# Stage A residual add (x2) for batches 0 to 2 moved from the Pool engine to the Vector engine; Pool schedule tables trimmed to match

A Trainium2 kernel in raw Bass, reviewed for correctness before it was run.

## The reference

~~~python
import numpy as np
import jax
import jax.numpy as jnp
def _softmax(x, axis=-1):
    return jax.nn.softmax(x, axis=axis)
def _gelu(x):
    return jax.nn.gelu(x, approximate=True)
def _silu(x):
    return jax.nn.silu(x)
def _sigmoid(x):
    return jax.nn.sigmoid(x)
def _layernorm(x, axis=-1, eps=1e-05):
    m = jnp.mean(x, axis=axis, keepdims=True)
    v = jnp.var(x, axis=axis, keepdims=True)
    return (x - m) / jnp.sqrt(v + eps)
def _scatter_add(tgt, idx, src, axis=0):
    return tgt.at[idx].add(src)
def _segment_sum(src, seg, n):
    return jax.ops.segment_sum(src, seg, n)
kernel_name = 'mk_flamingo_gated_d1_seqx_r4_ce8df3'
def setup_inputs(seed: int=0):
    np.random.seed(seed)
    _w = jnp.asarray
    def _rec_inputs():
        import jax
        import jax.numpy as jnp
        _rk = jax.random.key(seed)
        x = 4.136e-05 + 0.9999 * jax.random.normal(jax.random.fold_in(_rk, 1), (4, 512, 512), jnp.float32)
        _lenS = 512 - jax.random.randint(jax.random.fold_in(_rk, 7), (4,), 0, max(1, 512 // 4) + 1, jnp.int32)
        _lenS2 = 512 - jax.random.randint(jax.random.fold_in(_rk, 8), (4,), 0, max(1, 512 // 4) + 1, jnp.int32)
        _ctx_1024P = jax.random.normal(jax.random.fold_in(_rk, 11), (4, 16, 256), jnp.float32)
        _ctx_1024c = jax.random.dirichlet(jax.random.fold_in(_rk, 511), 0.3 * jnp.ones((16,), jnp.float32), (4, 512))
        _ctx_1024t = jnp.einsum('bsk,bkd->bsd', _ctx_1024c, _ctx_1024P)
        _ctx_1024t = _ctx_1024t * jax.lax.rsqrt(jnp.mean(jnp.square(_ctx_1024t)) + 1e-12) * 0.953939
        ctx_1024 = -0.000292821 + 1.00034 * (_ctx_1024t + 0.3 * jax.random.normal(jax.random.fold_in(_rk, 611), (4, 512, 256), jnp.float32))
        _g = jax.random.normal(jax.random.fold_in(_rk, 9001), (2, 1), jnp.float32)
        _g = jnp.sign(_g) * jnp.maximum(jnp.abs(_g), 1.0) + (_g == 0) * 1.0
        g_xattn = _g[0]
        g_ffn = _g[1]
        return (x, ctx_1024, g_xattn, g_ffn)
    x, ctx_1024, g_xattn, g_ffn = _rec_inputs()
    def _L0_xattn_setup():
        import jax, jax.numpy as jnp
        import numpy as np
        import math
        B, L, DM = (2, 512, 256)
        DS, DC, EXP = (16, 4, 2)
        DI = EXP * DM
        DR = math.ceil(DM / 16)
        DT_MIN, DT_MAX, DT_FLOOR = (0.001, 0.1, 0.0001)
        def _ssm_forward(hidden_states, z, in_proj_w, conv_w, conv_b, x_proj_w, dt_proj_w, dt_proj_b, A_log, D):
            b = hidden_states.shape[0]
            x = jnp.einsum('ed,bld->bel', in_proj_w, hidden_states)
            xp = jnp.pad(x, ((0, 0), (0, 0), (DC - 1, 0)))
            xc = jax.lax.conv_general_dilated(xp, conv_w[:, None, :], window_strides=(1,), padding='VALID', dimension_numbers=('NCH', 'OIH', 'NCH'), feature_group_count=DI)
            u = jax.nn.silu(xc + conv_b[None, :, None])
            x_dbl = jnp.einsum('ke,bel->bkl', x_proj_w, u)
            dt_lo = x_dbl[:, :DR]
            Bm = x_dbl[:, DR:DR + DS]
            Cm = x_dbl[:, DR + DS:]
            delta = jax.nn.softplus(jnp.einsum('er,brl->bel', dt_proj_w, dt_lo) + dt_proj_b[None, :, None])
            A = -jnp.exp(A_log)
            def step(state, xs):
                d_t, B_t, C_t, u_t = xs
                dA = jnp.exp(d_t[..., None] * A)
                state = state * dA + (d_t * u_t)[..., None] * B_t[:, None, :]
                y_t = jnp.einsum('ben,bn->be', state, C_t)
                return (state, y_t)
            xs = (jnp.moveaxis(delta, -1, 0), jnp.moveaxis(Bm, -1, 0), jnp.moveaxis(Cm, -1, 0), jnp.moveaxis(u, -1, 0))
            state0 = jnp.zeros((b, DI, DS), delta.dtype)
            _, ys = jax.lax.scan(step, state0, xs)
            y = jnp.moveaxis(ys, 0, -1)
            y = y + D[None, :, None] * u
            y = y * jax.nn.silu(z)
            return jnp.swapaxes(y, 1, 2)
        key = jax.random.key(seed)
        ks = jax.random.split(key, 8)
        hidden_states = jax.random.normal(ks[0], (B, L, DM), jnp.float32)
        z = jax.random.normal(ks[1], (B, DI, L), jnp.float32)
        in_proj_w = jax.random.normal(ks[2], (DI, DM), jnp.float32) * DM ** (-0.5)
        conv_w = jax.random.normal(ks[3], (DI, DC), jnp.float32) * DC ** (-0.5)
        conv_b = jnp.zeros((DI,), jnp.float32)
        x_proj_w = jax.random.normal(ks[4], (DR + 2 * DS, DI), jnp.float32) * DI ** (-0.5)
        dt_std = DR ** (-0.5)
        dt_proj_w = jax.random.uniform(ks[5], (DI, DR), jnp.float32, -dt_std, dt_std)
        dt = jnp.exp(jax.random.uniform(ks[6], (DI,), jnp.float32) * (math.log(DT_MAX) - math.log(DT_MIN)) + math.log(DT_MIN))
        dt = jnp.clip(dt, DT_FLOOR)
        dt_proj_b = dt + jnp.log(-jnp.expm1(-dt))
        A_log = jnp.log(jnp.broadcast_to(jnp.arange(1, DS + 1, dtype=jnp.float32), (DI, DS)))
        D = jnp.ones((DI,), jnp.float32)
        return dict(hidden_states=hidden_states, z=z, in_proj_w=in_proj_w, conv_w=conv_w, conv_b=conv_b, x_proj_w=x_proj_w, dt_proj_w=dt_proj_w, dt_proj_b=dt_proj_b, A_log=A_log, D=D)
    _L0_xattn_all = _L0_xattn_setup()
    _L0_xattn_in = {k: v for k, v in _L0_xattn_all.items() if k in ('in_proj_w', 'conv_w', 'conv_b', 'x_proj_w', 'dt_proj_w', 'dt_proj_b', 'A_log', 'D')}
    del _L0_xattn_all
    def _L0_ffn_setup():
        import jax, jax.numpy as jnp
        import numpy as np
        from jax import lax
        H = 512
        I = 352
        E = 16
        TOP_K = 6
        IS = 2 * I
        def _swiglu(x, w13_, w2_):
            gu = x @ w13_.T
            g, u = jnp.split(gu, 2, axis=-1)
            return jax.nn.silu(g) * u @ w2_.T
        key = jax.random.key(seed)
        ks = jax.random.split(key, 6)
        return {'hidden_states': jax.random.normal(ks[0], (1, 512, H), jnp.float32), 'gate_w': jax.random.normal(ks[1], (E, H), jnp.float32) * 0.02, 'w13': jax.random.normal(ks[2], (E, 2 * I, H), jnp.float32) * 0.02, 'w2': jax.random.normal(ks[3], (E, H, I), jnp.float32) * 0.02, 'sw13': jax.random.normal(ks[4], (2 * IS, H), jnp.float32) * 0.02, 'sw2': jax.random.normal(ks[5], (H, IS), jnp.float32) * 0.02}
    _L0_ffn_all = _L0_ffn_setup()
    _L0_ffn_in = {k: v for k, v in _L0_ffn_all.items() if k in ('gate_w', 'w13', 'w2', 'sw13', 'sw2')}
    del _L0_ffn_all
    return {'x': x, 'ctx_1024': ctx_1024, 'g_xattn': g_xattn, 'g_ffn': g_ffn, 'L0_xattn_in_proj_w': _L0_xattn_in['in_proj_w'], 'L0_xattn_conv_w': _L0_xattn_in['conv_w'], 'L0_xattn_conv_b': _L0_xattn_in['conv_b'], 'L0_xattn_x_proj_w': _L0_xattn_in['x_proj_w'], 'L0_xattn_dt_proj_w': _L0_xattn_in['dt_proj_w'], 'L0_xattn_dt_proj_b': _L0_xattn_in['dt_proj_b'], 'L0_xattn_A_log': _L0_xattn_in['A_log'], 'L0_xattn_D': _L0_xattn_in['D'], 'L0_ffn_gate_w': _L0_ffn_in['gate_w'], 'L0_ffn_w13': _L0_ffn_in['w13'], 'L0_ffn_w2': _L0_ffn_in['w2'], 'L0_ffn_sw13': _L0_ffn_in['sw13'], 'L0_ffn_sw2': _L0_ffn_in['sw2']}
def reference(x, ctx_1024, g_xattn, g_ffn, L0_xattn_in_proj_w, L0_xattn_conv_w, L0_xattn_conv_b, L0_xattn_x_proj_w, L0_xattn_dt_proj_w, L0_xattn_dt_proj_b, L0_xattn_A_log, L0_xattn_D, L0_ffn_gate_w, L0_ffn_w13, L0_ffn_w2, L0_ffn_sw13, L0_ffn_sw2):
    import jax
    import jax.numpy as jnp
    def _L0_xattn_ref(hidden_states, z, in_proj_w, conv_w, conv_b, x_proj_w, dt_proj_w, dt_proj_b, A_log, D):
        import jax, jax.numpy as jnp
        import numpy as np
        import math
        B, L, DM = (2, 512, 256)
        DS, DC, EXP = (16, 4, 2)
        DI = EXP * DM
        DR = math.ceil(DM / 16)
        DT_MIN, DT_MAX, DT_FLOOR = (0.001, 0.1, 0.0001)
        def _ssm_forward(hidden_states, z, in_proj_w, conv_w, conv_b, x_proj_w, dt_proj_w, dt_proj_b, A_log, D):
            b = hidden_states.shape[0]
            x = jnp.einsum('ed,bld->bel', in_proj_w, hidden_states)
            xp = jnp.pad(x, ((0, 0), (0, 0), (DC - 1, 0)))
            xc = jax.lax.conv_general_dilated(xp, conv_w[:, None, :], window_strides=(1,), padding='VALID', dimension_numbers=('NCH', 'OIH', 'NCH'), feature_group_count=DI)
            u = jax.nn.silu(xc + conv_b[None, :, None])
            x_dbl = jnp.einsum('ke,bel->bkl', x_proj_w, u)
            dt_lo = x_dbl[:, :DR]
            Bm = x_dbl[:, DR:DR + DS]
            Cm = x_dbl[:, DR + DS:]
            delta = jax.nn.softplus(jnp.einsum('er,brl->bel', dt_proj_w, dt_lo) + dt_proj_b[None, :, None])
            A = -jnp.exp(A_log)
            def step(state, xs):
                d_t, B_t, C_t, u_t = xs
                dA = jnp.exp(d_t[..., None] * A)
                state = state * dA + (d_t * u_t)[..., None] * B_t[:, None, :]
                y_t = jnp.einsum('ben,bn->be', state, C_t)
                return (state, y_t)
            xs = (jnp.moveaxis(delta, -1, 0), jnp.moveaxis(Bm, -1, 0), jnp.moveaxis(Cm, -1, 0), jnp.moveaxis(u, -1, 0))
            state0 = jnp.zeros((b, DI, DS), delta.dtype)
            _, ys = jax.lax.scan(step, state0, xs)
            y = jnp.moveaxis(ys, 0, -1)
            y = y + D[None, :, None] * u
            y = y * jax.nn.silu(z)
            return jnp.swapaxes(y, 1, 2)
        return _ssm_forward(hidden_states, z, in_proj_w, conv_w, conv_b, x_proj_w, dt_proj_w, dt_proj_b, A_log, D)
    def _L0_ffn_ref(hidden_states, gate_w, w13, w2, sw13, sw2):
        import jax, jax.numpy as jnp
        import numpy as np
        from jax import lax
        H = 512
        I = 352
        E = 16
        TOP_K = 6
        IS = 2 * I
        def _swiglu(x, w13_, w2_):
            gu = x @ w13_.T
            g, u = jnp.split(gu, 2, axis=-1)
            return jax.nn.silu(g) * u @ w2_.T
        B, S, Hd = hidden_states.shape
        x = hidden_states.reshape(-1, Hd)
        T = x.shape[0]
        scores = jax.nn.softmax(x @ gate_w.T, axis=-1)
        topk_w, topk_ids = lax.top_k(scores, TOP_K)
        topk_w = topk_w / (topk_w.sum(-1, keepdims=True) + 1e-20)
        combine = jnp.einsum('tk,tke->te', topk_w, jax.nn.one_hot(topk_ids, E, dtype=topk_w.dtype))
        def body(acc, ew):
            w13_e, w2_e, c_e = ew
            y = _swiglu(x, w13_e, w2_e)
            return (acc + c_e[:, None] * y, None)
        out, _ = lax.scan(body, jnp.zeros_like(x), (w13, w2, combine.T))
        out = out + _swiglu(x, sw13, sw2)
        return out.reshape(B, S, Hd)
    x = x + jnp.tanh(g_xattn[0]) * _L0_xattn_ref(ctx_1024, _layernorm(x, axis=-1), L0_xattn_in_proj_w, L0_xattn_conv_w, L0_xattn_conv_b, L0_xattn_x_proj_w, L0_xattn_dt_proj_w, L0_xattn_dt_proj_b, L0_xattn_A_log, L0_xattn_D)
    x = x + jnp.tanh(g_ffn[0]) * _L0_ffn_ref(_layernorm(x, axis=-1), L0_ffn_gate_w, L0_ffn_w13, L0_ffn_w2, L0_ffn_sw13, L0_ffn_sw2)
    return x
_drawn_inputs = setup_inputs
def setup_inputs(seed=0):
    import zlib
    import numpy as np
    out = dict(_drawn_inputs(seed))
    spreads = {'L0_xattn_conv_b': (0.0, 0.28), 'L0_xattn_D': (1.0, 0.2)}
    factors = {'L0_xattn_dt_proj_w': 6.688,
     'L0_xattn_dt_proj_b': 2.936,
     'L0_ffn_gate_w': 4.422,
     'L0_ffn_w13': 3.558,
     'L0_ffn_w2': 3.566}
    for name, (base, spread) in spreads.items():
        noise = np.random.default_rng([zlib.crc32(name.encode()), seed]).standard_normal(out[name].shape)
        drawn = base * np.exp(spread * noise) if base else spread * noise
        out[name] = jnp.asarray(drawn.astype(out[name].dtype))
    for name, factor in factors.items():
        out[name] = (out[name] * factor).astype(out[name].dtype)
    return out
~~~

## The kernel before

This version passed the check below.

Parts that the change does not touch are left out, as marked.

~~~python
from contextlib import ExitStack
import concourse.bass as bass
from concourse import mybir
F32 = mybir.dt.float32
F32R = mybir.dt.float32r
I32 = mybir.dt.int32
U32 = mybir.dt.uint32
ALU = mybir.AluOpType
ACT = mybir.ActivationFunctionType
AX = mybir.AxisListType
P = 128
NB, L, H = 4, 512, 512
DM, DI, DS, DR, DC = 256, 512, 16, 16, 4
J = DI // P
TC = L // P
COPIED = TC // 2
KC = DM // P
E, TOPK, I = 16, 6, 352
NX = E + 2
HK = H // P
IP = 384
IK = IP // P
WCOLS = HK * 2 * I + IK * H
W2AT = HK * 2 * I
ROW = H + NX + 2
TOKENS = NB * L
TT = TOKENS // P
NS = 2 * TT
ROUTED = TOPK * TT + E
TILES = NS + ROUTED
NT = TILES + 8
NR = E * TT + 16
HALF = TT // 2
SHARE = WCOLS // 2
PEELED = NS - 1
AHEAD = 5
FIRST_ROWS = {NS - 3: (NS, NS + 1), NS - 2: (NS + 2,), NS - 1: (NS + 3, NS + 4)}
EARLY = 4
PIECES = 8
EXP_AND_LN = "natural_log_exp_and_others"
SILU_AND_TANH = "silu_and_others"
DTP, BP, CP, XP = 0, 32, 64, 80
LN_EPS = 1e-5
PE_LEAD = {0: [("inproj", "pre", 0), ("inproj", "pre", 1), ("inproj", "pre", 2), ("inproj", "pre", 3), ("xproj", "pre", 0), ("xproj2", "pre", 0), ("inproj", "next", 0), ("dt", "pre", 0), ("dt", "pre", 1), ("dt", "pre", 2), ("dt", "pre", 3), ("bt", "pre", 0), ("dut", "pre", 0), ("dut", "pre", 1), ("dut", "pre", 2), ("dut", "pre", 3)]}
PE_FIRST = {3: [("inproj", "pre", 1)], 7: [("inproj", "pre", 2)], 11: [("inproj", "pre", 3)], 15: [("xproj", "pre", 0)], 19: [("xproj2", "pre", 0)],
# ... lines 46 to 48 left out
PE_SECOND = {3: [("xproj", "pre", 0), ("xproj2", "pre", 0)], 7: [("dt", "pre", 0), ("dt", "pre", 1)], 11: [("dt", "pre", 2)], 15: [("dt", "pre", 3)],
# ... lines 50 to 53 left out
PE_THIRD = {3: [("xproj", "pre", 0), ("xproj2", "pre", 0)], 7: [("dt", "pre", 0)], 11: [("dt", "pre", 1), ("dt", "pre", 2)],
# ... lines 55 to 57 left out
PE_LAST = {19: [("xlt", "epi", 0), ("xlt", "epi", 1)], 31: [("xlt", "epi", 2)], 35: [("xlt", "epi", 3)],
           43: [("szt", "own", 0), ("gate", "epi", 0), ("szt", "own", 1), ("gate2", "epi", 0)], 47: [("szt", "own", 2)], 55: [("szt", "own", 3)]}
ACT_LEAD = {0: [("inproj", "pre", 0), ("inproj", "pre", 1), ("inproj", "pre", 2), ("inproj", "pre", 3), ("silu", "pre", 0), ("setup", "pre", 0), ("xproj", "pre", 0), ("inproj", "next", 0), ("decay", "pre", 0), ("softplus", "pre", 0), ("decay", "pre", 1), ("softplus", "pre", 1), ("decay", "pre", 2), ("softplus", "pre", 2), ("decay", "pre", 3), ("softplus", "pre", 3), ("bt", "pre", 0), ("dut", "pre", 0), ("dut", "pre", 1), ("dut", "pre", 2), ("dut", "pre", 3)]}
ACT_FIRST = {3: [("rstd", "both", 0)], 7: [("inproj", "pre", 1)], 11: [("inproj", "pre", 2)],
# ... lines 62 to 67 left out
ACT_SECOND = {11: [("xproj", "pre", 0)], 15: [("decay", "pre", 0)], 19: [("decay", "pre", 1)], 23: [("decay", "pre", 2), ("softplus", "pre", 0)],
# ... lines 69 to 72 left out
              59: [("dut", "pre", 2), ("szt", "own", 0)],
              63: [("szt", "own", 1), ("szt", "own", 2), ("szt", "own", 3), ("dut", "pre", 3), ("gate", "epi", 0)]}
ACT_THIRD = {7: [("xproj", "pre", 0)], 11: [("decay", "pre", 0)], 19: [("decay", "pre", 1), ("softplus", "pre", 0)],
             23: [("decay", "pre", 2), ("softplus", "pre", 1)], 31: [("rstd", "both", 0), ("norm", "epi", 0)],
             43: [("decay", "pre", 3), ("bt", "pre", 0), ("softplus", "pre", 2), ("xlt", "epi", 0)],
             47: [("xlt", "epi", 1), ("softplus", "pre", 3), ("xlt", "epi", 2), ("xlt", "epi", 3)],
             51: [("dut", "pre", 0), ("siluz", "own", 0), ("table", "own", 0)], 55: [("szt", "own", 0)], 59: [("dut", "pre", 1)],
             63: [("szt", "own", 1), ("gate", "epi", 0), ("dut", "pre", 2), ("szt", "own", 2), ("dut", "pre", 3), ("szt", "own", 3)]}
ACT_LAST = {19: [("rstd", "both", 0)], 23: [("norm", "epi", 0)], 26: [("high", "last", 0)], 27: [("xlt", "epi", 0), ("xlt", "epi", 1)],
            28: [("high", "last", 1)], 30: [("high", "last", 2)], 32: [("high", "last", 3)], 34: [("high", "last", 4)], 36: [("high", "last", 5)],
            38: [("high", "last", 6)], 39: [("xlt", "epi", 2), ("xlt", "epi", 3)], 40: [("high", "last", 7)],
            43: [("siluz", "own", 0), ("table", "own", 0), ("szt", "own", 0)], 47: [("szt", "own", 1)], 55: [("szt", "own", 2)],
            59: [("szt", "own", 3), ("gate", "epi", 0)]}
DVE_LEAD = {0: [("inproj", "pre", 0), ("inproj", "pre", 1), ("inproj", "pre", 2), ("inproj", "pre", 3), ("dskm", "pre", 0), ("inproj", "next", 0), ("setup", "pre", 0), ("excess", "pre", 0), ("raise", "pre", 0), ("delta", "pre", 0), ("du", "pre", 0), ("excess", "pre", 1), ("raise", "pre", 1), ("delta", "pre", 1), ("du", "pre", 1), ("excess", "pre", 2), ("raise", "pre", 2), ("delta", "pre", 2), ("du", "pre", 2), ("excess", "pre", 3), ("raise", "pre", 3), ("delta", "pre", 3), ("du", "pre", 3), ("stats", "pre", 0)]}
DVE_FIRST = {3: [("nmr", "both", 0)], 7: [("inproj", "pre", 1)], 11: [("inproj", "pre", 2)], 15: [("inproj", "pre", 3)], 23: [("excess", "pre", 0)],
             31: [("delta", "pre", 0)], 35: [("excess", "pre", 1), ("excess", "pre", 2)], 39: [("inproj", "next", 0), ("inproj", "next", 1)],
             43: [("delta", "pre", 1), ("excess", "pre", 3)], 51: [("inproj", "next", 2), ("inproj", "next", 3), ("delta", "pre", 2)],
             55: [("delta", "pre", 3)], 59: [("stats", "pre", 0)]}
DVE_SECOND = {3: [("y", "epi", 0)], 15: [("excess", "pre", 0), ("x2", "epi", 0), ("x2", "epi", 1)], 19: [("excess", "pre", 1)],
              27: [("x2", "epi", 2), ("x2", "epi", 3), ("stats2", "epi", 0), ("inproj", "next", 0)], 31: [("nmr", "both", 0)],
              35: [("delta", "pre", 0), ("inproj", "next", 1)], 39: [("delta", "pre", 1), ("inproj", "next", 2), ("excess", "pre", 2)],
              47: [("inproj", "next", 3)], 51: [("delta", "pre", 2), ("excess", "pre", 3), ("gate", "epi", 0)], 55: [("delta", "pre", 3)],
              59: [("stats", "pre", 0)]}
DVE_THIRD = {3: [("y", "epi", 0)], 7: [("x2", "epi", 0)], 11: [("x2", "epi", 1), ("excess", "pre", 0)], 15: [("x2", "epi", 2), ("x2", "epi", 3)],
             19: [("excess", "pre", 1), ("stats2", "epi", 0)], 23: [("excess", "pre", 2), ("delta", "pre", 0)], 27: [("nmr", "both", 0)],
             35: [("gate", "late", 1), ("gate", "late", 2)], 39: [("delta", "pre", 1), ("excess", "pre", 3)],
             43: [("gate", "late", 3), ("gate", "late", 4), ("delta", "pre", 2), ("gate", "epi", 0)], 51: [("delta", "pre", 3)],
             59: [("stats", "pre", 0)]}
DVE_LAST = {3: [("y", "epi", 0)], 7: [("x2", "epi", 0)], 11: [("x2", "epi", 1)],
            15: [("x2", "epi", 2), ("x2", "epi", 3), ("stats2", "epi", 0), ("nmr", "both", 0)], 35: [("gate", "late", 1), ("gate", "late", 2)],
            43: [("gate", "late", 3), ("gate", "late", 4), ("gate", "epi", 0)]}
POOL_LEAD = {}
POOL_FIRST = {23: [("delta", "pre", 0)], 35: [("du", "pre", 0), ("delta", "pre", 1)], 39: [("delta", "pre", 2)], 47: [("du", "pre", 1)],
              51: [("du", "pre", 2), ("delta", "pre", 3)], 55: [("du", "pre", 3)]}
POOL_SECOND = {3: [("x2", "epi", 0)], 11: [("x2", "epi", 1), ("x2", "epi", 2)], 15: [("x2", "epi", 3)], 27: [("delta", "pre", 0)],
               35: [("delta", "pre", 1)], 39: [("du", "pre", 0), ("delta", "pre", 2)], 43: [("du", "pre", 1)],
               51: [("delta", "pre", 3), ("du", "pre", 2)], 55: [("du", "pre", 3)]}
POOL_THIRD = {3: [("x2", "epi", 0), ("x2", "epi", 1)], 7: [("x2", "epi", 2), ("x2", "epi", 3)], 19: [("delta", "pre", 0)], 27: [("delta", "pre", 1)],
              35: [("delta", "pre", 2), ("du", "pre", 0)], 39: [("du", "pre", 1)], 43: [("delta", "pre", 3), ("du", "pre", 2)], 55: [("du", "pre", 3)]}
POOL_LAST = {3: [("x2", "epi", 0)], 7: [("x2", "epi", 1)], 11: [("x2", "epi", 2), ("x2", "epi", 3)], 33: [("low", "last", 0)], 36: [("low", "last", 1)],
             39: [("low", "last", 2)], 42: [("low", "last", 3)], 45: [("low", "last", 4)], 48: [("low", "last", 5)], 51: [("low", "last", 6)],
             54: [("low", "last", 7)]}
SP_LEAD = {0: [("load", "next", 0), ("xrow", "pre", 0), ("xproj", "pre", 0)]}
SP_FIRST = {0: [("load", "next", 0)], 24: [("xrow", "pre", 0)], 28: [("xproj", "pre", 0)]}
SP_SECOND = {0: [("load", "next", 0)], 8: [("xproj", "pre", 0)], 12: [("x2", "epi", 0)], 28: [("rows", "epi", 0), ("xrow", "pre", 0)], 55: [("turned",
             "epi", 0)]}
SP_THIRD = {8: [("xproj", "pre", 0)], 12: [("x2", "epi", 0)], 28: [("rows", "epi", 0), ("xrow", "pre", 0)], 48: [("weights", "late", 0)], 51:
            [("turned", "epi", 0)]}
SP_LAST = {12: [("x2", "epi", 0)], 24: [("rows", "epi", 0)], 36: [("weights", "late", 0)], 43: [("turned", "epi", 0)]}
DVE_AFTER_A = {1: [("x2", 0), ("x2", 1)], 2: [("place", 0)], 3: [("nmr", 0), ("match", 1)], 5: [("gate2", 2)], 6: [("gate2", 4)],
               7: [("low", 5)], 8: [("low", 7)], 9: [("gate3", 1)], 10: [("gate3", 3)], 12: [("rank", 4)], 13: [("place", 3), ("match", 4)], 14: [("match", 6)],
               15: [("count", 1)], 19: [("tiles", 2)], 20: [("fill", 1)]}
DVE_AFTER_MUL = {0: [("rank", 2)], 1: [("x2", 2), ("x2", 3), ("stats2", 0)], 2: [("place", 1), ("match", 0)], 3: [("match", 2), ("match", 3)], 4: [("gate2", 1)],
                 5: [("gate2", 3)], 6: [("low", 4)], 7: [("low", 6)], 8: [("gate3", 0)], 9: [("gate3", 2)], 10: [("gate3", 4)], 11: [("rank", 3)],
                 12: [("place", 2)], 13: [("match", 5)], 14: [("match", 7), ("count", 0)], 15: [("experts", 0)], 16: [("experts", 1)],
                 17: [("tiles", 0)], 18: [("tiles", 1)], 19: [("fill", 0)], 21: [("low", 8)], 22: [("low", 9)], 23: [("low", 10)], 24: [("low", 11)]}
ACT_AFTER_A = {4: [("xlt", 0), ("norm", 2)], 5: [("xlt", 1), ("high", 4)], 6: [("xlt", 2)], 7: [("xlt", 3)],
               17: [("high", 8)], 18: [("high", 9)], 19: [("high", 10)], 20: [("high", 11)]}
ACT_AFTER_Y = {2: [("rstd", 0)], 3: [("norm", 0), ("norm", 1)], 4: [("norm", 3)], 5: [("high", 5)], 6: [("high", 6)], 7: [("high", 7)],
               8: [("exp", 3)], TT - 3: [("fetch", 2)]}
PE_AFTER_TURN = {4: [("xlt", 0)], 8: [("gate", 2), ("gate", 3)], 11: [("count", 1)]}
PE_AFTER_DOWN = {4: [("xlt", 1)], 5: [("xlt", 2)], 6: [("xlt", 3)], 7: [("gate", 0), ("gate", 1)]}
LISTS_LATE = 2
ENDING = 2
def by_run(lead, first, second, third, last):
    return {-1: lead, 0: first, 1: second, 2: third, 3: last}
PE_WORK = by_run(PE_LEAD, PE_FIRST, PE_SECOND, PE_THIRD, PE_LAST)
ACT_WORK = by_run(ACT_LEAD, ACT_FIRST, ACT_SECOND, ACT_THIRD, ACT_LAST)
DVE_WORK = by_run(DVE_LEAD, DVE_FIRST, DVE_SECOND, DVE_THIRD, DVE_LAST)
POOL_WORK = by_run(POOL_LEAD, POOL_FIRST, POOL_SECOND, POOL_THIRD, POOL_LAST)
SP_WORK = by_run(SP_LEAD, SP_FIRST, SP_SECOND, SP_THIRD, SP_LAST)
def batch_steps(work, b):
    out = []
    for at in range(DS * J):
        if b >= 0:
            out.append(("step", b, at))
        for kind, whose, i in work[b].get(at, ()):
            q = {"pre": b + 1, "next": b + 2, "epi": b - 1, "late": b - 2, "end": b - 1, "last": b, "own": b, "both": b}[whose]
# ... lines 151 to 153 left out
def bank_order():
    out = {}
    for b in range(-1, NB):
        for kind, q, i in batch_steps(PE_WORK, b):
            if kind not in ("step", "gate2", "xproj2"):
                out[kind, i, q] = len(out)
    return out
ORDER = bank_order()
ENDS = ((len(ORDER) + 1) // 2, len(ORDER) // 2)
def use(kind, i, q):
    return ORDER[kind, i, q] % 2, ORDER[kind, i, q] // 2
def stage_a(eng, work, handlers, between=None):
    def run(b):
        for kind, q, i in batch_steps(work, b):
# ... lines 168 to 174 left out
def mamba_moe(nc, x, ctxT, g_x, g_f, inT, convw, convb, xpT, dtwT, dtb, alog, dvec,
              gateT, wall, ident_d, iota_d, tri_d, ones_d, reset_d, steps_d, tile_d, ids_d, trash_d, out):
    rows_d = nc.dram_tensor("token_rows", (TOKENS + P, ROW), F32, kind="Internal").ap()
    list_d = nc.dram_tensor("token_lists", (P * NR, 1), I32, kind="Internal").ap()
    turned_d = nc.dram_tensor("token_rows_turned", (TT, P, H), F32, kind="Internal").ap()
    turned_v = turned_d.rearrange("(b c) p m -> b p c m", c=TC)
    c_d = nc.dram_tensor("c_rows", (NB, DS, L), F32, kind="Internal").ap()
# ... lines 182 to 185 left out
    with ExitStack() as ctx:
        def alloc(stack, name, shape, dt=F32):
            return stack.enter_context(nc.sbuf_tensor(name, shape, dt))
        def sem(name):
            return ctx.enter_context(nc.semaphore(name))
        banks = [ctx.enter_context(nc.psum_tensor(f"bank{i}", [P, 512], F32)) for i in range(8)]
# ... lines 192 to 238 left out
        szT = alloc(mem, "szT", [P, TC, H])
        delta, duT, u = (delta0, delta1), (duT0, duT1), (u0, u1)
        iota16 = alloc(mem, "iota16", [P, DS])
        cw = alloc(mem, "cw", [P, J, DC])
# ... lines 243 to 254 left out
        zero = alloc(mem, "zero", [P, ROW])
        xrow = alloc(mem, "xrow", [P, 2, TC, H])
        sz = xt[:, :, 0:L]
        bst = alloc(mem, "bst", [P, TC, 6])
# ... lines 259 to 263 left out
        nmr2 = alloc(mem, "nmr2", [P, TC])
        du = alloc(mem, "du", [P, J, L])
        y = du
        btn = alloc(mem, "btn", [P, TC, DS])
        btc = alloc(mem, "btc", [P, TC, DS])
# ... lines 269 to 349 left out
        summed = sem("summed")
        y_done = sem("y_done")
        szt_done = sem("szt_done")
        dskm_done = sem("dskm_done")
        x2_done = sem("x2_done")
        xadd_done = sem("xadd_done")
        bag2_done = sem("bag2_done")
        rstd2_done = sem("rstd2_done")
# ... lines 358 to 398 left out
        GATE_STEPS = 15
        N_LEAD = 2
        N_WARM = 4
        N_CONST = 10
        N_PLAN = 7
# ... lines 404 to 438 left out
        def _(sp):
# ... lines 440 to 459 left out
            def xrow_(q, _):
                if not (isinstance(q, int) and q < 2):
                    apart(sp, base_stored, 16 * (q - 1), "sp")
                    apart(sp, norm_done, TC * (q - 1), "sp")
                sp.dma_start(xrow[:, bass.ds(q % 2, 1)].rearrange("p a c h -> p (a c) h"),
                             x_rows[bass.ds(q, 1)].rearrange("a p c h -> p (a c) h")).then_inc(xrow_in, 16)
            def xproj(q, _):
# ... lines 467 to 469 left out
            def c_row(b, n):
# ... lines 471 to 474 left out
                sp.dma_start(crow[:, n % 4, :], src.partition_broadcast(P)).then_inc(crow_in[n % 4], 16)
            def step(b, at):
                n, j = divmod(at, J)
                if j:
# ... lines 479 to 488 left out
                if b == NB - 1 and n == DS - 1:
                    bank, m = use("szt", 3, b)
                    sp.wait_ge(full[bank], m + 1)
                    for t in range(4):
                        x_load(t)
            def x2(b, _):
                apart(sp, xadd_done, TC * (b + 1), "sp")
                sp.dma_start(out_v[bass.ds(b, 1)].rearrange("a p c h -> p (a c) h"), xrow[:, bass.ds(b % 2, 1)].rearrange("p a c h -> p (a c) h")).then_inc(base_stored, 16)
            def rows(b, _):
                sp.wait_ge(norm_done, TC * (b + 1))
# ... lines 499 to 518 left out
            def x_load(t):
# ... lines 520 to 522 left out
                sp.dma_start(xt[:, t % 4, 0:H], turned_d[t % TT]).then_inc(loaded[t % 4], 16)
            stage_a(sp, SP_WORK, {"load": load, "xrow": xrow_, "xproj": xproj, "step": step, "x2": x2, "rows": rows, "turned": turned_, "weights": weights}, first_rows)
            x2(NB - 1, 0)
            for t in range(4, 10):
                x_load(t)
# ... lines 528 to 544 left out
        def _(act):
# ... lines 546 to 588 left out
            def siluz(b, _):
# ... lines 590 to 593 left out
                for j in range(J):
                    nc.scalar.activation(sz[:, j, :], xrow[:, bass.ds(b % 2, 1), j, :].rearrange("p a t -> p (a t)"),
                                         ACT.Silu, bias=nmr[:, j:j + 1], scale=rstd[:, j:j + 1]).then_inc(siluz_done, 1)
            def xproj(q, _):
# ... lines 598 to 604 left out
            def decay(q, j):
# ... lines 606 to 608 left out
                act.wait_ge(full[bank], m + 1)
                nc.scalar.activation(delta[q % 2][:, j, :], of_first("dt", j, q)[:], ACT.Relu, bias=dtbias[:, j:j + 1]).then_inc(floor_done, 1)
                nc.scalar.activation(sw[:, j, :], of_first("dt", j, q)[:], ACT.Abs, bias=dtbias[:, j:j + 1]).then_inc(gone[bank], 1)
                act.wait_ge(gone[bank], m + 1)
                nc.scalar.activation(sw[:, j, :], sw[:, j, :], ACT.Exp, scale=-1.0).then_inc(se_done, 1)
            def softplus(q, j):
                if j == 0:
                    at_least(act, xadd_done, TC * (q - 1))
                act.wait_ge(se_done, J * q + j + 1)
                nc.scalar.activation(du[:, j, :], sw[:, j, :], ACT.Ln, bias=one[:]).then_inc(sw_done, 1)
            def norm(b, _):
                for t in range(TC):
                    norm_chunk(b, t)
            def norm_chunk(b, t):
                act.wait_ge(nmr2_done, b + 1)
                act.wait_ge(rows_stored, 16 * (b + 1))
                nc.scalar.activation(rowb[:, t, 0:H], xrow[:, b % 2, t, :], ACT.Identity, bias=nmr2[:, t:t + 1],
                                     scale=rstd2[:, t:t + 1]).then_inc(norm_done, 1)
            def dut(q, j):
# ... lines 628 to 631 left out
            def szt(b, t):
                bank, m = use("szt", t, b)
                act.wait_ge(full[bank], m + 1)
                at_least(act, y_done, TC * (b - 1) + t + 1)
                nc.scalar.activation(szT[:, t, :], misc[bank][:], ACT.Copy, scale=tgx[:, 0:1]).then_inc(gone[bank], 1)
                act.sem_inc(szt_done, 1)
            def step(b, at):
                n, j = divmod(at, J)
                if j == 0:
# ... lines 641 to 643 left out
                at_least(act, scanned, (b * DS + n - 2) * J + j + 1)
                nc.scalar.activation(dA[:, 4 * (n % 2) + j, :], delta[b % 2][:, j, :],
                                     ACT.Exp, scale=aneg[:, j, n:n + 1]).then_inc(dA_done, 1)
            def scale_b(b, n):
# ... lines 648 to 675 left out
            def high(b, k):
# ... lines 677 to 681 left out
                nc.scalar.copy(w[:, at:at + size], wraw[:, at:at + size]).then_inc(*split(0, k, PIECES))
            stage_a(act, ACT_WORK, {"high": high, "setup": setup, "table": exp_and_ln, "rstd": rstd_, "inproj": inproj, "silu": silu, "siluz": siluz, "xproj": xproj, "bt": bt,
                                    "decay": decay, "softplus": softplus, "norm": norm, "dut": dut, "szt": szt, "step": step,
                                    "xlt": xlt, "gate": gate})
            def fetch(e):
# ... lines 687 to 773 left out
        def _(pool):
            def step(b, at):
                n, j = divmod(at, J)
                i = (b * DS + n) * J + j
                if i >= NB * DS * J - ENDING:
                    return
                if j == 0:
                    pool.wait_ge(crow_in[n % 4], 16 * (b * (DS // 4) + n // 4 + 1))
                pool.wait_ge(scanned, i + 1)
                at_least(pool, summed, i - 3)
                nc.gpsimd.tensor_tensor(hc[:, j, :], hs[:, j, :], crow[:, n % 4, :], ALU.mult).then_inc(hc_done, 1)
            def low(b, k):
                if k == 0:
                    pool.wait_ge(delta_done, J * NB)
                    pool.wait_ge(cd_stored, 16 * NB)
                    pool.wait_ge(summed, b * DS * J + J * J)
                split_wait(pool, 0, k, PIECES)
                at, size = k * (WCOLS // PIECES), WCOLS // PIECES
                ins = nc.gpsimd.tensor_tensor(w[:, WCOLS + at:WCOLS + at + size], wraw[:, at:at + size], w[:, at:at + size], ALU.subtract)
                if k == PIECES - 1:
                    ins.then_inc(wl_done, 1)
            def x2_(b, t):
                pool.wait_ge(y_done, TC * b + t + 1)
                nc.gpsimd.tensor_tensor(xrow[:, b % 2, t, :], y[:, t, :], xrow[:, b % 2, t, :], ALU.add).then_inc(xadd_done, 1)
            def delta_(q, j):
                i, dj = J * q + j, delta[q % 2][:, j, :]
                pool.wait_ge(floor_done, i + 1)
                pool.wait_ge(se_done, i + 1)
                nc.gpsimd.tensor_tensor(dj, dj, sw[:, j, :], ALU.add).then_inc(raised, 1)
                pool.wait_ge(raised, 2 * i + 1)
                pool.wait_ge(st_done, i + 1)
                nc.gpsimd.tensor_tensor(dj, dj, (st1, st2)[j % 2][:], ALU.subtract).then_inc(raised, 1)
            def du_(q, j):
                i = J * q + j
                pool.wait_ge(delta_done, i + 1)
                pool.wait_ge(silu_done, i + 1)
                nc.gpsimd.tensor_tensor(du[:, j, :], delta[q % 2][:, j, :], u[q % 2][:, j, :], ALU.mult).then_inc(du_done, 1)
            stage_a(pool, POOL_WORK, {"step": step, "x2": x2_, "delta": delta_, "du": du_, "low": low})
            def split_low(e):
                at = (e % 2) * 2 * WCOLS
                apart(pool, wh_done, 2 * (e + 1), "pool")
                nc.gpsimd.tensor_tensor(columns(w, at + WCOLS, WCOLS), wraw[:], columns(w, at, WCOLS), ALU.subtract).then_inc(wl_done, 1)
            def gather(t, s):
                if isinstance(t, int) and t < NS + 4:
                    pool.wait_ge(xl_done, t - 3)
                else:
                    apart(pool, xt_turned, t - 3, "pool")
                    apart(pool, cc_done, t - 3, "pool")
                apart(pool, gid_done, t + 1, "pool")
                pool.indirect_dma_start(xt[:, s, :], None, rows_d[:, :],
                                        bass.IndirectOffsetOnAxis(ap=gid[:, s:s + 1], axis=0)).then_inc(gathered[s], 16)
            def all_added(t, k):
                for s in range(4):
                    apart(pool, added[s], through(t - 4 if s >= k else t, s) if isinstance(t, int) else 4 * t - 4 * k + (16 if s < k else 0), "pool")
            def add_plain(t, s):
                pool.wait_ge(ys_done, t + 1)
                at = P * (t % TT)
                pool.dma_start(out_rows[at:at + P, :], ys[:, s, :], accum_op=ALU.add).then_inc(added[s], 16)
            def add(t, s):
                apart(pool, ys_done, t + 1, "pool")
                apart(pool, aid_done, t + 1, "pool")
                pool.indirect_dma_start(out_rows, bass.IndirectOffsetOnAxis(ap=aid[:, s:s + 1], axis=0), ys[:, s, :], None,
                                        bounds_check=TOKENS - 1, oob_is_err=False, compute_op=ALU.add).then_inc(added[s], 16)
            def list_tokens(i):
                if i == 0:
                    pool.wait_ge(blank_in, 16)
                    pool.wait_ge(plan_in, 16 * N_PLAN)
                if i % TOPK == 0:
                    pool.wait_ge(pos_ready, i // TOPK + 1)
                for c in range(4 * i, 4 * i + 4):
                    chunk = c // (TC * TOPK) * TC + c % TC
                    pool.indirect_dma_start(list_d[:, :], bass.IndirectOffsetOnAxis(ap=posi[:, c:c + 1], axis=0),
# ... lines 846 to 854 left out
            for t in range(TC):
                x2_(NB - 1, t)
            pool.wait_ge(base_stored, 16 * (NB - 1))
            for t in range(NS):
# ... lines 859 to 890 left out
        def _(dve):
# ... lines 892 to 908 left out
            def stats(q, _):
# ... lines 910 to 912 left out
                for c in range(TC):
                    nc.vector.bn_stats(bst[:, c, :], xrow[:, bass.ds(q % 2, 1), c, :].rearrange("p a h -> p (a h)")).then_inc(bst_done, 1)
                apart(dve, bst_done, TC * (q + 1), "dve")
                for c in range(TC):
# ... lines 917 to 940 left out
            def excess(q, j):
# ... lines 942 to 944 left out
                nc.vector.tensor_scalar((st1, st2)[j % 2][:], sw[:, j, :], 1.0, -1.0, ALU.add, ALU.add).then_inc(st_done, 1)
            def delta_(q, j):
                i, dj = J * q + j, delta[q % 2][:, j, :]
                dve.wait_ge(sw_done, i + 1)
                dve.wait_ge(raised, 2 * (i + 1))
                nc.vector.tensor_tensor(dj, dj, du[:, j, :], ALU.add).then_inc(delta_done, 1)
            def raise_(q, j):
                i, dj = J * q + j, delta[q % 2][:, j, :]
                dve.wait_ge(floor_done, i + 1)
                nc.vector.tensor_tensor(dj, dj, sw[:, j, :], ALU.add).then_inc(raised, 1)
                dve.wait_ge(raised, 2 * i + 1)
                dve.wait_ge(st_done, i + 1)
                nc.vector.tensor_tensor(dj, dj, (st1, st2)[j % 2][:], ALU.subtract).then_inc(raised, 1)
            def du_(q, j):
                i = J * q + j
                dve.wait_ge(delta_done, i + 1)
                dve.wait_ge(silu_done, i + 1)
                nc.vector.tensor_tensor(du[:, j, :], delta[q % 2][:, j, :], u[q % 2][:, j, :], ALU.mult).then_inc(du_done, 1)
            def step(b, at):
                n, j = divmod(at, J)
                i = (b * DS + n) * J + j
                dve.wait_ge(dA_done, i + 1)
                dve.wait_ge(turned, i + 1)
                at_least(dve, hc_done, i - 3)
                nc.vector.tensor_tensor_scan(hs[:, j, :], dA[:, 4 * (n % 2) + j, :], dbu[j % 2][:], 0.0,
                                             ALU.mult, ALU.add).then_inc(scanned, 1)
            def y_(b, _):
                if b == NB - 1:
                    bank, m = use("szt", 3, b)
                else:
                    bank, m = use("dut", 3, b + 1)
                dve.wait_ge(full[bank], m + 1)
                bank, m = use("szt", 3, b)
                dve.wait_ge(gone[bank], m + 1)
                dve.wait_ge(summed, (b + 1) * DS * J)
                for t in range(TC):
                    nc.vector.tensor_tensor(y[:, t, :], ysum[t][:], szT[:, t, :], ALU.mult).then_inc(y_done, 1)
            def x2_(b, t):
                dve.wait_ge(xadd_done, TC * b + t + 1)
                nc.vector.bn_stats(bst2[:, t, :], row(xrow, b, t)).then_inc(x2_done, 1)
            def stats2(b, _):
                apart(dve, x2_done, TC * (b + 1), "dve")
                for t in range(TC):
                    ins = nc.vector.bn_aggr(bag2[:, t, :], bst2[:, t, :])
                ins.then_inc(bag2_done, 1)
            def gate(b, part):
                last = b == NB - 1
                done = [(0, 1, 4, 7, 10)[part]]
                steps = GATE_STEPS * b
                def chained(ins):
                    ins.then_inc(gate_step, 1)
                    done[0] += 1
                    apart(dve, gate_step, steps + done[0], "dve")
                if part == 0:
                    bank, m = (0, 0) if last else use("gate", 0, b)
                    at = banks[6] if last else misc[bank]
                    logits = at[:, 0:TC * E].rearrange("p (c e) -> p c e", e=E)
                    if last:
                        dve.wait_ge(epi_full, TC + 1)
                    else:
                        dve.wait_ge(full[bank], m + 1)
                    chained(nc.vector.tensor_reduce(mx[:], logits, AX.X, ALU.max))
                    nc.vector.tensor_tensor(lgs[:], logits, mx[:].unsqueeze(2).to_broadcast([P, TC, E]),
                                            ALU.subtract).then_inc(epi_gone if last else gone[bank], 1)
                    return
                if part == 1:
                    dve.wait_ge(exp_done, b + 1)
                    chained(nc.vector.tensor_reduce(sm[:], ex[:], AX.X, ALU.add))
                    chained(nc.vector.reciprocal(rsm[:], sm[:]))
                    chained(nc.vector.tensor_tensor(sc[:], ex[:], rsm[:].unsqueeze(2).to_broadcast([P, TC, E]), ALU.mult))
                    return
                if part == 2:
                    for t in range(TC):
# ... lines 1018 to 1071 left out
            def match_choices(q, half):
# ... lines 1073 to 1077 left out
                else:
                    chained(nc.vector.tensor_reduce(posf[:], eqb[:], AX.X, ALU.add))
                    nc.vector.tensor_copy(posi[:, q * TC * TOPK:(q + 1) * TC * TOPK].rearrange("p (k c) -> p c k", c=TC),
                                          posf[:]).then_inc(pos_ready, 1)
            stage_a(dve, DVE_WORK, {"stats": stats, "inproj": inproj, "excess": excess, "delta": delta_, "step": step, "y": y_,
                                    "x2": x2_, "nmr": nmr_, "stats2": stats2, "gate": gate, "setup": setup, "dskm": dskm_, "raise": raise_, "du": du_})
            def count_tiles(half):
                if half:
# ... lines 1086 to 1161 left out
            def low_piece(e, k):
                size, base = WCOLS // EARLY, (e % 2) * 2 * WCOLS
                at = k * size
                split_wait(dve, e, k, EARLY)
                low = nc.vector.tensor_tensor(w[:, base + WCOLS + at:base + WCOLS + at + size], wraw[:, at:at + size],
                                              w[:, base + at:base + at + size], ALU.subtract)
                if k == EARLY - 1:
                    low.then_inc(wl_done, 1)
            def next_weights(t):
                e = dve.value_load(meta[0:1, 2, bass.ds(t, 1)], min_val=0, max_val=NX - 1)
# ... lines 1172 to 1176 left out
            def beside(work, t):
                for kind, i in work.get(t, ()):
                    if kind == "x2":
                        x2_(NB - 1, i)
                    elif kind == "stats2":
                        stats2(NB - 1, i)
# ... lines 1183 to 1192 left out
                    elif kind == "gate3":
                        gate(NB - 1, i)
                    elif kind == "low":
                        low_piece(i // EARLY, i % EARLY)
                    elif kind == "count":
# ... lines 1198 to 1259 left out
        def _(pe):
# ... lines 1261 to 1304 left out
            def dut(q, j):
                pe.wait_ge(du_done, J * q + j + 1)
                bank, done = claim("dut", j, q)
                for t in range(TC):
                    mm = nc.tensor.transpose(bank[:, t * P:(t + 1) * P], du[:, j, t * P:(t + 1) * P], ident[:])
                mm.then_inc(done, 1)
            def skip(b, j):
# ... lines 1312 to 1314 left out
            def add_product(b, n, j):
                cols = slice(j * P, (j + 1) * P)
                if n == 0 and j == 0:
                    at_least(pe, y_done, TC * b)
                    pe.wait_ge(dskm_done, J)
                if n < J and j == J - 1:
# ... lines 1321 to 1329 left out
                mm.then_inc(summed, 1)
            def step(b, at):
                n, j = divmod(at, J)
                before = (b, n - 1) if n else None if isinstance(b, int) and b == 0 else (b - 1, DS - 1)
# ... lines 1334 to 1371 left out
            def count_tokens(part, counts):
# ... lines 1373 to 1375 left out
                return nc.tensor.matmul(counts[:, E * HALF:2 * E * HALF], ones[:], sel[:, :, at:at + HALF], start=True, stop=True)
            stage_a(pe, PE_WORK, {"xproj2": xproj2, "inproj": inproj, "xproj": xproj, "bt": bt, "dt": dt, "dut": dut, "step": step,
                                 "szt": szt, "xlt": xlt, "gate": gate, "gate2": gate2})
            def last_xlt(t):
# ... lines 1380 to 1411 left out
            def up(t, s, chunks, off):
# ... lines 1413 to 1416 left out
                for k in chunks:
                    high, low = xh[:, s, k * P:(k + 1) * P], xl[:, s, k * P:(k + 1) * P]
                    for n, (xx, ww) in enumerate(((high, 0), (high, WCOLS), (low, 0))):
                        first, last = k == 0 and n == 0, k == HK - 1 and n == 2
                        nc.tensor.matmul(gate_bank[:, 0:I], xx, columns(w, off + ww + k * 2 * I, I), start=first, stop=last)
# ... lines 1422 to 1432 left out
            def down(t, s, off):
                pe.wait_ge(al_done, t + 1)
                at_least(pe, ys_done, t)
                for k in range(IK):
                    high, low = ah[:, s, k * P:(k + 1) * P], al[:, s, k * P:(k + 1) * P]
                    for n, (aa, ww) in enumerate(((high, 0), (high, WCOLS), (low, 0))):
                        mm = nc.tensor.matmul(banks[7][:], aa, columns(w, off + ww + W2AT + k * H, H),
                                              start=k == 0 and n == 0, stop=k == IK - 1 and n == 2)
# ... lines 1441 to 1466 left out
            up(0, 0, (0, 1, 2, 3), 0)
            pe.wait_ge(y_done, TC * NB)
            for t in range(1, PEELED):
                if t == TT:
# ... lines 1471 to 1488 left out
def kernel(**inputs):
# ... lines 1490 to 1511 left out
    arrays = {
# ... lines 1513 to 1516 left out
        "ident_d": np.eye(P, dtype=np.float32), "iota_d": np.tile(np.arange(DS, dtype=np.float32), (P, 1)),
        "tri_d": np.triu(np.ones((P, P), np.float32), 1), "ones_d": np.ones((P, P), np.float32), "reset_d": reset,
        "steps_d": np.tile(np.arange(TT, dtype=np.float32) * P, (P, 1)), "tile_d": np.tile(number, (P, 1, 1)),
# ... lines 1520 to 1523 left out
    args = [nc.dram_tensor(k, v.shape, mybir.dt.from_np(v.dtype), kind="ExternalInput").ap() for k, v in arrays.items()]
    out = nc.dram_tensor("out_x", (NB, L, H), F32, kind="ExternalOutput").ap()
# ... lines 1526 to 1529 left out
~~~

## The change

The residual add `xrow + y` that closes each Mamba batch is taken off Pool, where it stood among the `hc` products that pace the scan. For batches 0 to 2 the Vector engine now does the add just before the `bn_stats` that consumes it. It uses the schedule places that the Vector engine's `x2` items already occupy. Pool keeps the add only for the last batch, after stage A, and its tables lose their `x2` entries.

~~~diff
--- before.py
+++ after.py
@@ -103,16 +103,14 @@
             43: [("gate", "late", 3), ("gate", "late", 4), ("gate", "epi", 0)]}
 POOL_LEAD = {}
 POOL_FIRST = {23: [("delta", "pre", 0)], 35: [("du", "pre", 0), ("delta", "pre", 1)], 39: [("delta", "pre", 2)], 47: [("du", "pre", 1)],
               51: [("du", "pre", 2), ("delta", "pre", 3)], 55: [("du", "pre", 3)]}
-POOL_SECOND = {3: [("x2", "epi", 0)], 11: [("x2", "epi", 1), ("x2", "epi", 2)], 15: [("x2", "epi", 3)], 27: [("delta", "pre", 0)],
-               35: [("delta", "pre", 1)], 39: [("du", "pre", 0), ("delta", "pre", 2)], 43: [("du", "pre", 1)],
-               51: [("delta", "pre", 3), ("du", "pre", 2)], 55: [("du", "pre", 3)]}
-POOL_THIRD = {3: [("x2", "epi", 0), ("x2", "epi", 1)], 7: [("x2", "epi", 2), ("x2", "epi", 3)], 19: [("delta", "pre", 0)], 27: [("delta", "pre", 1)],
-              35: [("delta", "pre", 2), ("du", "pre", 0)], 39: [("du", "pre", 1)], 43: [("delta", "pre", 3), ("du", "pre", 2)], 55: [("du", "pre", 3)]}
-POOL_LAST = {3: [("x2", "epi", 0)], 7: [("x2", "epi", 1)], 11: [("x2", "epi", 2), ("x2", "epi", 3)], 33: [("low", "last", 0)], 36: [("low", "last", 1)],
-             39: [("low", "last", 2)], 42: [("low", "last", 3)], 45: [("low", "last", 4)], 48: [("low", "last", 5)], 51: [("low", "last", 6)],
-             54: [("low", "last", 7)]}
+POOL_SECOND = {27: [("delta", "pre", 0)], 35: [("delta", "pre", 1)], 39: [("du", "pre", 0), ("delta", "pre", 2)], 43: [("du", "pre", 1)], 51: [("delta",
+               "pre", 3), ("du", "pre", 2)], 55: [("du", "pre", 3)]}
+POOL_THIRD = {19: [("delta", "pre", 0)], 27: [("delta", "pre", 1)], 35: [("delta", "pre", 2), ("du", "pre", 0)], 39: [("du", "pre", 1)], 43: [("delta",
+              "pre", 3), ("du", "pre", 2)], 55: [("du", "pre", 3)]}
+POOL_LAST = {33: [("low", "last", 0)], 36: [("low", "last", 1)], 39: [("low", "last", 2)], 42: [("low", "last", 3)], 45: [("low", "last", 4)], 48:
+             [("low", "last", 5)], 51: [("low", "last", 6)], 54: [("low", "last", 7)]}
 SP_LEAD = {0: [("load", "next", 0), ("xrow", "pre", 0), ("xproj", "pre", 0)]}
 SP_FIRST = {0: [("load", "next", 0)], 24: [("xrow", "pre", 0)], 28: [("xproj", "pre", 0)]}
 SP_SECOND = {0: [("load", "next", 0)], 8: [("xproj", "pre", 0)], 12: [("x2", "epi", 0)], 28: [("rows", "epi", 0), ("xrow", "pre", 0)], 55: [("turned",
              "epi", 0)]}
@@ -807,9 +805,9 @@
                 i = J * q + j
                 pool.wait_ge(delta_done, i + 1)
                 pool.wait_ge(silu_done, i + 1)
                 nc.gpsimd.tensor_tensor(du[:, j, :], delta[q % 2][:, j, :], u[q % 2][:, j, :], ALU.mult).then_inc(du_done, 1)
-            stage_a(pool, POOL_WORK, {"step": step, "x2": x2_, "delta": delta_, "du": du_, "low": low})
+            stage_a(pool, POOL_WORK, {"step": step, "delta": delta_, "du": du_, "low": low})
             def split_low(e):
                 at = (e % 2) * 2 * WCOLS
                 apart(pool, wh_done, 2 * (e + 1), "pool")
                 nc.gpsimd.tensor_tensor(columns(w, at + WCOLS, WCOLS), wraw[:], columns(w, at, WCOLS), ALU.subtract).then_inc(wl_done, 1)
@@ -979,8 +977,11 @@
                 dve.wait_ge(summed, (b + 1) * DS * J)
                 for t in range(TC):
                     nc.vector.tensor_tensor(y[:, t, :], ysum[t][:], szT[:, t, :], ALU.mult).then_inc(y_done, 1)
             def x2_(b, t):
+                if b < NB - 1:
+                    dve.wait_ge(y_done, TC * b + t + 1)
+                    nc.vector.tensor_tensor(xrow[:, b % 2, t, :], y[:, t, :], xrow[:, b % 2, t, :], ALU.add).then_inc(xadd_done, 1)
                 dve.wait_ge(xadd_done, TC * b + t + 1)
                 nc.vector.bn_stats(bst2[:, t, :], row(xrow, b, t)).then_inc(x2_done, 1)
             def stats2(b, _):
                 apart(dve, x2_done, TC * (b + 1), "dve")
~~~

## The check

The check is the build for the chip, then a run in the instruction-level simulator with its race detector on. The run must end, and the outputs must be finite and agree with the reference within bounds. The ways it can end:

A. it passes
B. a data race: two accesses to the same memory (SBUF, PSUM or DRAM) that nothing orders, a PSUM bank conflict among them
C. a semaphore race: a wait that different increments can meet, or an increment or clear that is not ordered with a wait and can change what the wait sees
D. deadlock or hang: instructions wait on each other for ever, whether the build finds the cycle, the simulator stops, or the run times out
E. NaN or inf turns up in an output or on the way
F. wrong values: finite, but they differ from the reference by more than the check allows
G. a read of memory that was never written or still holds another tile's data, or an access out of bounds
H. the build refuses the kernel: no space, an operand or instruction that the hardware rules do not allow, or a check of the builder such as low-precision accumulation
I. the chip stops the program with an error

## The review, before the run

**Data touched.** The moved instruction reads `y[:, t, :]`, reads and writes `xrow[:, b % 2, t, :]`, and increments `xadd_done`.

- `y` is written on the same engine in `y_`. The Vector page of the Trainium skill says program order alone does not make a same-engine read-after-write safe. `dve.wait_ge(y_done, TC * b + t + 1)` covers it. Safe.
- `bn_stats` reads the sum after `dve.wait_ge(xadd_done, TC * b + t + 1)`. Safe.
- `siluz` on ScalarE reads the same `xrow` half earlier. `y` needs `szT`, which comes from `sz`, and `y_` waits for the last `szt` evacuation. Safe.
- `y = du`, so a later batch's `Ln` overwrites `y`. `softplus` guards this with `at_least(act, xadd_done, TC * (q - 1))`. The memory is safe, but the wait needs a timing check.
- The SP store `x2` waits for `TC * (b + 1)` of `xadd_done`. The memory is safe.

**Counts.** `xadd_done` gets 4 per batch: Vector for batches 0 to 2, Pool for batch 3, 16 in total. Pool's last adds wait for `y_done` of batch 3, and Vector produces that after it has waited for its own earlier increments. The two writers are ordered, so no wait can be met by the wrong increment.

**Shapes and numerics.** Operands and operation are unchanged, all SBUF fp32 from partition 0. The SBUF use and the result are the same.

**Program order, where the producer moved.** `batch_steps` appends `("step", b, at)` first and then the work listed at `at`. Pool did the adds of run 1 after steps 3, 11, 11 and 15. Vector has them in `DVE_SECOND`: t=0,1 after step 15 and t=2,3 after step 27. That table is unchanged, so the last two adds now come twelve steps later.

Consumers of `xadd_done` in run 1 (b=1, epilogue batch 0):

1. SP: `SP_SECOND` has `12: [("x2", "epi", 0)]`, waiting for 4. SP stands there until Vector passes step 27. Vector's step 27 needs `hc_done` at local 24, so Pool needs `crow` rows 0 to 5. This holds only if SP prefetches at least two rows ahead. Those lines are not shown; `crow` has four slots and there is a `first_rows` hook, so it probably does.

2. ScalarE: `ACT_SECOND` has `23: [("decay", "pre", 2), ("softplus", "pre", 0)]`. Here q = b+1 = 2, so `softplus(2, 0)` waits for `xadd_done` ≥ 4·(2−1) = 4. ScalarE has issued step 23, so `dA_done` is 64+24 = 88. It gives no more `dA` until this wait is met.

3. Vector: after step 23 it enters step 24 with i = 64+24 = 88 and `dve.wait_ge(dA_done, i + 1)`, that is 89. The adds for t=2 and t=3 lie behind steps 24 to 27. `xadd_done` stands at 2.

ScalarE therefore waits for `xadd_done` 4, which only Vector can give after step 27. Vector waits for `dA_done` 89, which only ScalarE can give after `softplus`. `dA_done` is incremented only in ScalarE's `step`, once per step, so nothing else can break the cycle. Pool no longer has an `x2` entry in `POOL_SECOND`. Before the change, Pool's last add after step 15 needed nothing from ScalarE beyond step 15.

**Other runs.** In run 2, `softplus` comes at ScalarE step 19 and wants 8. `DVE_THIRD` finishes its adds at step 15, so that order holds. SP's `x2` at 12 needs Vector step 15, thus `hc_done` at local 12 and rows 0 to 2. That is fine. Run 3 has no `softplus`. Run 0 asks for `TC * 0`, already met.

**Least trusted place.** The pairing of `DVE_SECOND[27]` with `ACT_SECOND[23]` through `xadd_done`. Nothing in the accesses before that point looks like an earlier race.

Chances: A 3%, B 2%, C 1%, D 92%, E 0.5%, F 0.5%, G 0.5%, H 0.5%, I 0%.

Forecast: D

## The result

The version deadlocked.

~~~text
DeadlockException: Deadlock detected!
simulate(): machine quiescent with 5 timeline(s) still parked — deadlock:
  core 0 I-134: parked on SemWait { wait: SyncWait { sync_type: semaphore, id: 146, ant_name: Some("xadd_done"), wait_mode: sem_ge_imm, wait_value: Some(4), wait_reg: None }, receive_overhead_ns: 0 }
  core 0 I-2763: parked on SemWait { wait: SyncWait { sync_type: semaphore, id: 138, ant_name: Some("scanned"), wait_mode: sem_ge_imm, wait_value: Some(89), wait_reg: None }, receive_overhead_ns: 8 }
  core 0 I-5459: parked on SemWait { wait: SyncWait { sync_type: semaphore, id: 137, ant_name: Some("dA_done"), wait_mode: sem_ge_imm, wait_value: Some(89), wait_reg: None }, receive_overhead_ns: 11 }
  core 0 I-864: parked on SemWait { wait: SyncWait { sync_type: semaphore, id: 146, ant_name: Some("xadd_done"), wait_mode: sem_ge_imm, wait_value: Some(4), wait_reg: None }, receive_overhead_ns: 4 }
  core 0 I-8994: parked on SemWait { wait: SyncWait { sync_type: semaphore, id: 135, ant_name: Some("g_done"), wait_mode: sem_ge_imm, wait_value: Some(23), wait_reg: None }, receive_overhead_ns: 12 }
  Core 0: ACT waits for PL, PL waits for DVE, DVE waits for ACT.
  The program has branches, so an instruction said to be still to come may never run.
  Core 0: ACT is stuck at I-864 (EventSemaphore, just before kernel.py:616): xadd_done (Sem146) is 2 and must be >= 4. PL I-3393 (TensorTensor, kernel.py:795) would add 1, but comes 390 instructions after I-2763, where PL is stuck; 13 more instructions would add to it.
  Core 0: PL is stuck at I-2763 (EventSemaphore, just before kernel.py:782): scanned (Sem138) is 88 and must be >= 89. DVE I-5460 (TensorScalarPtr, kernel.py:967) would add 1, but comes 1 instruction after I-5459, where DVE is stuck; 167 more instructions would add to it.
  Core 0: DVE is stuck at I-5459 (EventSemaphore, just before kernel.py:967): dA_done (Sem137) is 88 and must be >= 89. ACT I-872 (Activation, kernel.py:643) would add 1, but comes 6 instructions after I-864, where ACT is stuck; 167 more instructions would add to it.
  Core 0: PE is stuck at I-8994 (EventSemaphore, just before kernel.py:1340): g_done (Sem135) is 22 and must be >= 23. ACT I-870 (Activation, kernel.py:660) would add 1, but comes 5 instructions after I-864, where ACT is stuck; 41 more instructions would add to it.
  Core 0: SP is stuck at I-134 (DMACopy, kernel.py:494): xadd_done (Sem146) is 2 and must be >= 4. PL I-3393 (TensorTensor, kernel.py:795) would add 1, but comes 390 instructions after I-2763, where PL is stuck; 13 more instructions would add to it.
~~~

## The repair

A later version passed the same check. Against the failing version:

~~~diff
--- before.py
+++ after.py
@@ -82,20 +82,20 @@
             28: [("high", "last", 1)], 30: [("high", "last", 2)], 32: [("high", "last", 3)], 34: [("high", "last", 4)], 36: [("high", "last", 5)],
             38: [("high", "last", 6)], 39: [("xlt", "epi", 2), ("xlt", "epi", 3)], 40: [("high", "last", 7)],
             43: [("siluz", "own", 0), ("table", "own", 0), ("szt", "own", 0)], 47: [("szt", "own", 1)], 55: [("szt", "own", 2)],
             59: [("szt", "own", 3), ("gate", "epi", 0)]}
 DVE_LEAD = {0: [("inproj", "pre", 0), ("inproj", "pre", 1), ("inproj", "pre", 2), ("inproj", "pre", 3), ("dskm", "pre", 0), ("inproj", "next", 0), ("setup", "pre", 0), ("excess", "pre", 0), ("raise", "pre", 0), ("delta", "pre", 0), ("du", "pre", 0), ("excess", "pre", 1), ("raise", "pre", 1), ("delta", "pre", 1), ("du", "pre", 1), ("excess", "pre", 2), ("raise", "pre", 2), ("delta", "pre", 2), ("du", "pre", 2), ("excess", "pre", 3), ("raise", "pre", 3), ("delta", "pre", 3), ("du", "pre", 3), ("stats", "pre", 0)]}
 DVE_FIRST = {3: [("nmr", "both", 0)], 7: [("inproj", "pre", 1)], 11: [("inproj", "pre", 2)], 15: [("inproj", "pre", 3)], 23: [("excess", "pre", 0)],
              31: [("delta", "pre", 0)], 35: [("excess", "pre", 1), ("excess", "pre", 2)], 39: [("inproj", "next", 0), ("inproj", "next", 1)],
              43: [("delta", "pre", 1), ("excess", "pre", 3)], 51: [("inproj", "next", 2), ("inproj", "next", 3), ("delta", "pre", 2)],
              55: [("delta", "pre", 3)], 59: [("stats", "pre", 0)]}
-DVE_SECOND = {3: [("y", "epi", 0)], 15: [("excess", "pre", 0), ("x2", "epi", 0), ("x2", "epi", 1)], 19: [("excess", "pre", 1)],
-              27: [("x2", "epi", 2), ("x2", "epi", 3), ("stats2", "epi", 0), ("inproj", "next", 0)], 31: [("nmr", "both", 0)],
+DVE_SECOND = {3: [("y", "epi", 0)], 7: [("x2", "epi", 0)], 9: [("x2", "epi", 1)], 11: [("x2", "epi", 2)], 13: [("x2", "epi", 3)], 15: [("excess", "pre", 0)], 19: [("excess", "pre", 1)],
+              27: [("stats2", "epi", 0), ("inproj", "next", 0)], 31: [("nmr", "both", 0)],
               35: [("delta", "pre", 0), ("inproj", "next", 1)], 39: [("delta", "pre", 1), ("inproj", "next", 2), ("excess", "pre", 2)],
               47: [("inproj", "next", 3)], 51: [("delta", "pre", 2), ("excess", "pre", 3), ("gate", "epi", 0)], 55: [("delta", "pre", 3)],
               59: [("stats", "pre", 0)]}
 DVE_THIRD = {3: [("y", "epi", 0)], 7: [("x2", "epi", 0)], 11: [("x2", "epi", 1), ("excess", "pre", 0)], 15: [("x2", "epi", 2), ("x2", "epi", 3)],
              19: [("excess", "pre", 1), ("stats2", "epi", 0)], 23: [("excess", "pre", 2), ("delta", "pre", 0)], 27: [("nmr", "both", 0)],
              35: [("gate", "late", 1), ("gate", "late", 2)], 39: [("delta", "pre", 1), ("excess", "pre", 3)],
              43: [("gate", "late", 3), ("gate", "late", 4), ("delta", "pre", 2), ("gate", "epi", 0)], 51: [("delta", "pre", 3)],
              59: [("stats", "pre", 0)]}
 DVE_LAST = {3: [("y", "epi", 0)], 7: [("x2", "epi", 0)], 11: [("x2", "epi", 1)],
~~~

## Why

The new `x2_` on Vector now produces `xadd_done` for batches 0 to 2, but the places in `DVE_SECOND` were left as they were. Those places had been chosen for `bn_stats`, which consumes the sum.

Vector's order in run 1 is set by these two entries, which hold the four adds of batch 0:

- `15: [("excess", "pre", 0), ("x2", "epi", 0), ("x2", "epi", 1)]`
- `27: [("x2", "epi", 2), ("x2", "epi", 3), ("stats2", "epi", 0), ("inproj", "next", 0)]`

`batch_steps` puts the step itself before the work listed at it. So the adds for t=0 and t=1 come after step 15, then steps 16 to 27, then the adds for t=2 and t=3.

ScalarE's order in run 1 is step 23, then `23: [("decay", "pre", 2), ("softplus", "pre", 0)]`, then step 24. Here q = b + 1 = 2, so `at_least(act, xadd_done, TC * (q - 1))` asks for 4.

The counts at the stop:

- `xadd_done` is 2, from t=0 and t=1. ScalarE is parked before the `Ln` of `softplus`, in front of step 24.
- ScalarE has issued 64 + 24 = 88 `dA` increments. Vector's scan at step 24 has i = (1·16 + 6)·4 = 88 and waits for `dA_done` ≥ 89. The adds for t=2 and t=3 lie behind it.

ScalarE waits for two adds that Vector holds behind step 27. Vector waits for the `dA` that ScalarE holds behind that wait. Neither can move.

The other three parks follow from this. Pool waits for `scanned` ≥ 89, the scan that Vector cannot issue. PE waits for `g_done` 23, which ScalarE I-870 would give, five instructions after the parked I-864. SP waits for the same `xadd_done` ≥ 4 before its store.

The tool draws the circle through Pool, because it names I-3393 as an instruction that would raise `xadd_done`. That is the `x2_` add on Pool, which is now called only for the last batch, after stage A. The nearer increments are Vector's own: 16 in all less 2 leaves 14, of which 10 are Vector's and 4 Pool's. This matches "1" plus "13 more".

Before the change, Pool's `POOL_SECOND` did all four adds by step 15, which needs no `dA` past step 15, so ScalarE's wait after step 23 could be met. Vector's `x2` at 27 only read the sum.

The repair changes only `DVE_SECOND`. It puts the adds at 7, 9, 11 and 13. The fourth now needs `dA_done` no higher than 64 + 14 = 78, which ScalarE has given before it reaches `softplus`. This removes the cycle itself; the wait and its reason stay in place.

Taking t=2 and t=3 out of 27 is the part that matters. Moving t=0 and t=1 is not needed to break this cycle, as both had already run. `excess` stays at 15 and `stats2` and `inproj` stay at 27, so they have nothing to do with it.

Moving only t=2 and t=3 to step 23, or to an earlier place that still comes after t=0 and t=1 at 15, should do (not run). Placing that `softplus` later on ScalarE might also do (not run). Dropping its wait would not be a cure: `y = du`, so the `Ln` into `du[:, j, :]` could overwrite `y` before the add reads it (not run).

`DVE_THIRD` and `DVE_LAST` are unchanged in the version that passed, so runs 2 and 3 needed no repair. What the placement costs in time is not shown.

## On a chip

Yes. The two engines would wait on each other's semaphores for ever, and the run would end in an execution timeout. This rests on the code's wait order and on the Trainium skill's "Debugging Trainium Hangs", which lists unsatisfiable semaphore waits as a cause of hangs; it was not run on a chip.

## The review in hindsight

The review named the cause and the letter. The deciding step was to treat the moved add as a producer and list the consumers of `xadd_done` in run 1 against the unchanged `DVE_SECOND`. It then gave each wait a number: 4 wanted with 2 present, and `dA_done` 89 wanted with 88 present. The tool printed the same four values.

One sentence is inexact: "the last two adds now come twelve steps later". The add for t=3 moved from 15 to 27, but the one for t=2 moved from 11 to 27, which is sixteen steps. This does not touch the conclusion.

The doubt left open about SP's prefetch is closed by the run. Pool is parked on `scanned` at i = 88, which follows its `crow_in` wait for n = 6, so that row had arrived while SP stood at its store. The review did not follow the stall to PE and Pool, which are only consequences.

## What to carry to other kernels

When work moves to another engine, list every wait on the semaphore it increments and check the new place in that engine's program order, even if the counts and memory ordering still hold. A schedule place chosen for a consumer may be too late for the producer. For each such wait, ask what the waiting engine issues next and whether the new producer needs that first. When a deadlock report names an instruction that would raise a semaphore, look for nearer producers on the other engines before accepting its circle.
